# A change to a kernel

A Trainium2 kernel in raw Bass. Each change is traced through the code before it is run; then its result is given, and at the end why.

## The inputs

The reference program's inputs, by name, type and shape:

~~~text
L0_attn_hidden_states: float32 [4, 256, 512]
L0_attn_Wq: float32 [512, 4096]
L0_attn_bq: float32 [4096]
L0_attn_Wk: float32 [512, 4096]
L0_attn_bk: float32 [4096]
L0_attn_Wv: float32 [512, 4096]
L0_attn_bv: float32 [4096]
L0_attn_Wo: float32 [4096, 512]
L0_attn_bo: float32 [512]
L0_attn_gq: float32 [4096]
L0_attn_gk: float32 [4096]
L0_ffn_lora_A: float32 [8, 16, 512]
L0_ffn_lora_B: float32 [8, 512, 16]
L0_ffn_W: float32 [512, 512]
L0_ffn_bias: float32 [512]
L0_ffn_lora_weights: float32 [8]
L0_c: float32 [4, 512]
L0_wmod: float32 [512, 3072]
~~~

## The kernel

This version passes the check below. Parts that the changes do not touch are left out, as marked.

~~~python
import concourse.bass as bass
from concourse import mybir
from concourse.alu_op_type import AluOpType as ALU
from contextlib import ExitStack
F32 = mybir.dt.float32
F32R = mybir.dt.float32r
ACT = mybir.ActivationFunctionType
AX = mybir.AxisListType
B, S, D = 4, 256, 512
H, HD = 32, 128
INNER = H * HD
T = B * S
P = 128
KT = D // P
NT = T // P
QT = S // P
HALF = T // 2
NG = H // 2
UNITS = 2 * B
NU = NG * UNITS
LN_EPS, RMS_EPS = 1e-5, 1e-6
SOFTMAX_SCALE = HD ** -0.5
NR, RANK = 8, 16
LORA_SCALE = 2.0
PARTS = ((0, 0), (0, 1), (1, 0))
SA, CA, GA, SB, CB, GB = range(6)
LAST_PAIR = {0: (0, 1), 1: (2, 3), 2: (4, 5)}
def after(eng, sem, n):
    if isinstance(n, int) and n <= 0:
        return
    eng.wait_ge(sem, n)
# ... lines 32 to 36 left out
def adaln_block(nc, x, wq, bq, wk, bk, wv, bv, wo, bo, gq, gk, lora_a, lora_b, w_ffn, b_ffn,
                lora_w, c, wmod, out):
    ctx = ExitStack()
    with ctx:
        def sb(name, shape, dt=F32):
            return ctx.enter_context(nc.sbuf_tensor(name, shape, dt))
        def sem(name):
            return ctx.enter_context(nc.semaphore(name))
        qk_dram = nc.dram_tensor("qk_spill", [H, 2, P, T], F32, kind="Internal").ap()
        gate_dram = nc.dram_tensor("gate_rows", [2, B, D], F32, kind="Internal").ap()
        hT = [sb("hT_hi", [P, KT, T], F32R), sb("hT_lo", [P, KT, T], F32R)]
        attn = sb("attn", [P, NT, D])
        v = [sb("v_hi", [P, NT, 2 * HD], F32R), sb("v_lo", [P, NT, 2 * HD], F32R)]
        wv_raw = sb("wv_raw", [P, KT, 2 * HD])
        wvs = [sb("wv_hi", [P, KT, 2 * HD], F32R), sb("wv_lo", [P, KT, 2 * HD], F32R)]
        wo_raw = sb("wo_raw", [P, 2, D])
        wos = [sb("wo_hi", [P, 2, D], F32R), sb("wo_lo", [P, 2, D], F32R)]
        qk_raw = sb("qk_raw", [P, 2, 2, T])
        qks = [sb("qk_hi", [P, 2, 2, T], F32R), sb("qk_lo", [P, 2, 2, T], F32R)]
        prob = sb("prob", [P, 2, QT, S])
        pT = [sb("pT_hi", [P, 2, QT, S], F32R), sb("pT_lo", [P, 2, QT, S], F32R)]
        oT = [sb("oT_hi", [P, 2, T], F32R), sb("oT_lo", [P, 2, T], F32R)]
        rk = sb("rk", [P, T])
        wstage = sb("wstage", [P, 4096])
        ident = sb("ident", [P, P])
        ones = sb("ones", [P, P])
# ... lines 63 to 69 stand in the diff
        stats = sb("stats", [P, NT, 6])
        mv = sb("mv", [P, NT, 2])
        norm = sb("norm", [P, 4, NT])
        rms = sb("rms", [P, 4, 2 * NT])
        qscale = sb("qscale", [P, 2, NT])
        rowmax = sb("rowmax", [P, 2, QT])
        negmax = sb("negmax", [P, 2, QT])
        rowsum = sb("rowsum", [P, 2, QT])
        rowinv = sb("rowinv", [P, 2, QT])
        lora_coef = sb("lora_coef", [P, 2])
        gate_row = sb("gate_row", [B, 2, D])
        gate_sign = sb("gate_sign", [B, 2, D])
        w_raw = wstage[:, 0:2048].rearrange("p (j w k n) -> p j w k n", j=2, w=2, k=KT)
        ws = [t[:, :, :, 0:D].rearrange("p j w (k n) -> p j w k n", k=KT) for t in qks]
        square = attn[:, 0:4, :]
        sumsq = attn[:, 4:8, :]
        x_sb = qk_raw[:, :, :, :].rearrange("p j w t -> p (j w t)").rearrange("p (n d) -> p n d", n=NT)
        wmod_a = attn[:, :, :].rearrange("p n d -> p (n d)").rearrange("p (k m) -> p k m", k=KT)
        wmod_b = wstage[:, :].rearrange("p (k m) -> p k m", k=KT)
        h_tmp = [prob[:, n, :, :].rearrange("p q s -> p (q s)") for n in range(2)] + [
            rk[:, n * HALF:(n + 1) * HALF] for n in range(2)]
        ffn_raw = qk_raw[:, 0, :, :].rearrange("p w t -> p (w t)").rearrange("p (o d) -> p o d", o=KT)
        lora_a_raw = qk_raw[:, 1, 0, 0:D]
        lora_b_raw = qk_raw[:, 1, 0, D:2 * D]
        ffnT = [t[:, 0, :, :].rearrange("p w t -> p (w t)").rearrange("p (k o) -> p k o", k=KT) for t in qks]
        aT = [t[:, :, :].rearrange("p k n -> p (k n)")[:, 0:D] for t in wvs]
        bT = [t[:, :, :].rearrange("p k n -> p (k n)")[:, D:2 * D] for t in wvs]
# ... lines 97 to 101 left out
        bank = [ctx.enter_context(nc.psum_tensor(f"bank{i}", [P, 512], F32)) for i in range(8)]
        s_bank = [bank[0], bank[1]]
        pT_bank = [bank[2], bank[3]]
        o_bank = [bank[4], bank[5]]
        aux_bank = [bank[6], bank[7]]
        x_in = [sem(f"x_in{i}") for i in range(NT // 2)]
        small_in, mod_in = sem("small_in"), sem("mod_in")
# ... lines 109 to 116 stand in the diff
            sem("xn_ready"), sem("hT_mm"), sem("h_affine"), sem("hT_hi_ready"), sem("hT_lo_ready"))
        w_in = [sem("w_in0"), sem("w_in1")]
        w_hi, w_lo = sem("w_hi"), sem("w_lo")
        proj_mm, squared, summed, scaled = sem("proj_mm"), sem("squared"), sem("summed"), sem("scaled")
        spilled = [sem("spilled0"), sem("spilled1")]
        rms_mm, rms_var, rms_root, rms_cols = sem("rms_mm"), sem("rms_var"), sem("rms_root"), sem("rms_cols")
        rk_mm, rk_ready = sem("rk_mm"), sem("rk_ready")
        wv_in, wo_in, bo_in = sem("wv_in"), sem("wo_in"), sem("bo_in")
        wv_hi, wv_lo, wo_hi, wo_lo = sem("wv_hi_done"), sem("wv_lo_done"), sem("wo_hi_done"), sem("wo_lo_done")
        qk_in = [sem("qk_in0"), sem("qk_in1")]
        k_normed, qk_hi, qk_lo = sem("k_normed"), sem("qk_hi_done"), sem("qk_lo_done")
        score_mm, max_done, negmax_done, exp_done, inv_done, prob_ready = (
            sem("score_mm"), sem("max_done"), sem("negmax_done"), sem("exp_done"), sem("inv_done"), sem("prob_ready"))
        pT_mm, pT_hi, pT_lo = sem("pT_mm"), sem("pT_hi_done"), sem("pT_lo_done")
        o_mm, o_hi, o_lo = sem("o_mm"), sem("o_hi_done"), sem("o_lo_done")
        v_mm, v_hi, v_lo = sem("v_mm"), sem("v_hi_done"), sem("v_lo_done")
        wo_mm, attn_added = sem("wo_mm"), sem("attn_added")
        ffn_in, ffn_mm, ffn_hi, ffn_lo = sem("ffn_in"), sem("ffn_mm"), sem("ffn_hi"), sem("ffn_lo")
        gate_stored, gate_in, bias_in, x_again = (
            sem("gate_stored"), sem("gate_in"), sem("bias_in"), [sem(f"x_again{i}") for i in range(B)])
        gate_mm, lora_in = sem("gate_mm"), sem("lora_in")
        gate_ready, gate_w_in = sem("gate_ready"), sem("gate_w_in")
        attn_gated, x_under, last_gated, x_done = sem("attn_gated"), sem("x_under"), sem("last_gated"), sem("x_done")
        var2, root2, xn2, h2_mm, h2_affine, h2_hi, h2_lo = (
            sem("var2"), sem("root2"), sem("xn2"), sem("h2_mm"), sem("h2_affine"), sem("h2_hi"), sem("h2_lo"))
        hl_mm, hl_hi, hl_lo = sem("hl_mm"), sem("hl_hi"), sem("hl_lo")
        bias_gated, x_biased, out_mm, out_gated, out_ready, stored = (
            sem("bias_gated"), sem("x_biased"), sem("out_mm"), sem("out_gated"), sem("out_ready"), sem("stored"))
        x_tiles = x.rearrange("b (q p) d -> p (b q) d", p=P)
        out_tiles = out.rearrange("b (q p) d -> p (b q) d", p=P)
        wmod_t = wmod.rearrange("(k p) m -> p k m", p=P)
# ... lines 148 to 150 left out
        def at(ap, i):
            if isinstance(i, int):
                return ap[i]
            return ap[bass.ds(i, 1)].rearrange("o ... -> (o ...)") if len(ap.shape) == 1 else drop(ap[bass.ds(i, 1)])
        def drop(ap):
            names = "abcdefg"[:len(ap.shape) - 1]
            return ap.rearrange(f"o {' '.join(names)} -> (o {names[0]}) {' '.join(names[1:])}")
# ... lines 158 to 163 stand in the diff
                for w in range(2):
# ... lines 165 to 189 stand in the diff
                last = isinstance(g, int) and g == NG - 1
                if not last:
                    for j in range(2):
                        after(sp, qk_lo, 2 * (2 * g + j) + 2)
                        load_qk(g + 1, j)
                if isinstance(g, int) and g == 0:
                    after(sp, mod_ready, 4)
                    for i, m in enumerate((GA, GB)):
                        sp.dma_start(wmod_b[:, :, i * D:(i + 1) * D], wmod_t[:, :, m * D:(m + 1) * D]).then_inc(gate_w_in, 16)
                if last:
                    after(sp, gate_ready, 2)
                    sp.dma_start(gate_dram.rearrange("g b d -> b g d"), gate_row[:, :, :]).then_inc(gate_stored, 16)
                    sp.wait_ge(gate_stored, 16)
                    for g in range(2):
                        sp.dma_start(gates[:, g], gate_dram[g].rearrange("(a b) d -> a b d", a=1).to_broadcast([P, B, D])).then_inc(gate_in, 16)
            loop_peeled(sp, NG, pair_b)
            after(sp, qk_lo, 2 * (H - 1))
            sp.dma_start(ffn_raw, w_ffn.rearrange("(o p) d -> p o d", p=P)).then_inc(ffn_in, 16)
            after(sp, qk_lo, 2 * H)
            sp.dma_start(lora_a_raw, lora_a.rearrange("n r d -> (n r) d")).then_inc(lora_in, 16)
            for n in range(NR):
                sp.dma_start(lora_b_raw.rearrange("p (o n r) -> p o n r", n=NR, r=RANK)[:, :, n, :],
                             lora_b[n].rearrange("(o p) r -> p o r", p=P)).then_inc(lora_in, 16)
            after(sp, ffn_mm, 6)
            for t in range(0, NT, 2):
                sp.dma_start(x_sb[:, t:t + 2, :], x_tiles[:, t:t + 2, :]).then_inc(x_again[t // 2], 16)
            after(sp, wo_lo, NG)
            sp.dma_start(bias_bc, b_ffn.rearrange("(a d) -> a d", a=1).to_broadcast([P, D])).then_inc(bias_in, 16)
            for t in range(NT):
                after(sp, out_ready, t + 1)
                sp.dma_start(out_tiles[:, t, :], attn[:, t, :]).then_inc(stored, 16)
            sp.wait_ge(stored, 16 * NT)
        @block.gpsimd
        def _(pool):
            nc.gpsimd.memset(ones[:], 1.0).then_inc(ones_ready, 1)
            nc.gpsimd.memset(ident[:], 0.0).then_inc(ident_ready, 1)
            pool.wait_ge(ident_ready, 1)
            nc.gpsimd.affine_select(out=ident[:], in_=ident[:], compare_op=ALU.not_equal, fill=1.0, base=0,
# ... lines 228 to 230 left out
            def pair_a(g):
                for j in range(2):
                    h = 2 * g + j
                    for s in range(4):
                        after(pool, squared, 4 * h + s + 1)
                        after(pool, summed, 4 * h - 4 + s + 1)
                        if isinstance(g, int) and h == 0:
                            nc.gpsimd.tensor_copy(sumsq[:, s], square[:, s]).then_inc(summed, 1)
                        else:
                            nc.gpsimd.tensor_tensor(sumsq[:, s], sumsq[:, s], square[:, s], ALU.add).then_inc(summed, 1)
            def split_lo(dst, raw, hi, done):
                nc.gpsimd.tensor_tensor(dst, raw, hi.bitcast(F32), ALU.subtract).then_inc(done, 1)
# ... lines 243 to 250 stand in the diff
                after(pool, wv_hi, g + 1)
                split_lo(wvs[1][:, :, :], wv_raw[:, :, :], wvs[0][:, :, :], wv_lo)
            def lo_wo(g):
                after(pool, wo_hi, g + 1)
# ... lines 255 to 263 stand in the diff
                if not last:
                    after(pool, wv_lo, g + 1)
                    pool.dma_start(wv_raw[:, :, :], at(wv_t, g + 1)).then_inc(wv_in, 16)
                    norm_k(g + 1, 0)
                    lo_wv(g + 1)
                    lo_qk(g + 1, 0)
                lo_wo(g)
                if not last:
                    after(pool, wo_lo, g + 1)
                    pool.dma_start(wo_raw[:, :, :], at(wo_t, g + 1)).then_inc(wo_in, 16)
                    norm_k(g + 1, 1)
                    lo_qk(g + 1, 1)
            loop_peeled(pool, NG, pair_b)
            pool.wait_ge(gate_in, 32)
            for t in range(NT):
                pool.wait_ge(attn_added, 8 * (NG - 2) + t + 1)
                nc.gpsimd.tensor_tensor(attn[:, t], attn[:, t], gates[:, 0, t // QT], ALU.mult).then_inc(attn_gated, 1)
            for t in range(NT):
                pool.wait_ge(attn_gated, t + 1)
                pool.wait_ge(x_again[t // 2], 16)
                nc.gpsimd.tensor_tensor(attn[:, t], attn[:, t], x_sb[:, t], ALU.add).then_inc(x_under, 1)
            pool.wait_ge(bias_in, 16)
            for b in range(B):
                after(pool, x_biased, 2 * b - 2)
                nc.gpsimd.tensor_tensor(gb_bias[:, b % 2], gates[:, 1, b], bias_bc, ALU.mult).then_inc(bias_gated, 1)
                pool.wait_ge(bias_gated, b + 1)
                for t in (2 * b, 2 * b + 1):
                    pool.wait_ge(xn2, t + 1)
# ... lines 292 to 307 stand in the diff
                if n == 0:
                    act.wait_ge(mod_ready, 2)
                if n >= 4:
                    act.wait_ge(hT_lo_ready, n - 3)
                for i in range(2):
                    b = 2 * half + i
                    nc.scalar.activation(h_tmp[n % 4][:, i * S:(i + 1) * S], bank[n][:, i * S:(i + 1) * S], ACT.Identity,
                                         scale=mod1[:, 1, k, b:b + 1], bias=mod1[:, 0, k, b:b + 1]).then_inc(h_affine, 1)
            def pair_a(g):
                for j in range(2):
                    h = 2 * g + j
                    for s in range(4):
                        w = s // 2
                        after(act, proj_mm, 4 * h + s + 1)
                        after(act, summed, 4 * h - 4 + s + 1)
                        if s == 0:
                            after(act, vec_now_a, h + 1)
                        nc.scalar.activation(square[:, s], bank[4 * j + s][:, :], ACT.Square,
                                             bias=vec_now[:, j, w:w + 1]).then_inc(squared, 1)
            def hi_copy(dst, src, done):
                nc.scalar.activation(dst, src, ACT.Copy).then_inc(done, 1)
# ... lines 329 to 335 left out
                hi_copy(wos[0][:, :, :], wo_raw[:, :, :], wo_hi)
            def hi_qk(g, j, w):
                h = 2 * g + j
                if w:
                    after(act, k_normed, h + 1)
                else:
# ... lines 342 to 348 stand in the diff
                hi_copy(v[0][:, s, :], aux_bank[s % 2][:, 0:2 * HD], v_hi)
            def exp(g, u, i):
                b = i % B
                after(act, negmax_done, u + 1)
                after(act, pT_mm, u - 1)
                for q in range(QT):
                    t = QT * b + q
                    nc.scalar.activation(prob[:, i % 2, q, :], s_bank[i % 2][:, q * S:(q + 1) * S], ACT.Exp,
                                         scale=qscale[:, 0, t:t + 1], bias=negmax[:, i % 2, q:q + 1],
# ... lines 358 to 365 left out
                if b == 0:
                    after(act, vec_now_b, h + 1)
                nc.scalar.activation(oT[0][:, j, b * S:(b + 1) * S], o_bank[i % 2][:, 0:S], ACT.Identity,
                                     bias=vec_now[:, j, 4:5]).then_inc(o_hi, 1)
            def root(b):
                act.wait_ge(var2, b + 1)
# ... lines 372 to 382 stand in the diff
            for s in range(4, NT):
                hi_v(s, s)
            hi_qk(0, 1, 0)
            hi_qk(0, 1, 1)
            exp(0, 0, 0)
            exp(0, 1, 1)
            hi_pT(0, 0)
            exp(0, 2, 2)
            def pair_b(g):
                first, last = isinstance(g, int) and g == 0, isinstance(g, int) and g == NG - 1
                for i in range(UNITS):
# ... lines 394 to 398 left out
                    if i in (1, 2) and not last:
                        hi_qk(g + 1, 0, i - 1)
                    if i == 4:
                        hi_wo(g)
                    if i in (5, 6) and not last:
                        hi_qk(g + 1, 1, i - 5)
# ... lines 405 to 415 left out
                            root(i - B - 2)
            def hi_ffn(n):
                act.wait_ge(ffn_mm, n + 1)
                ps = aux_bank[n % 2]
                if n < 4:
                    hi_copy(ffnT[0][:, n, :], ps[:, :], ffn_hi)
# ... lines 422 to 428 stand in the diff
                for half in range(2):
                    n = 2 * b + half
                    act.wait_ge(h2_mm, n + 1)
                    after(act, h2_lo, n - 1)
                    for i in range(2):
                        k = 2 * half + i
                        nc.scalar.activation(h2_tmp[:, n % 2, i * S:(i + 1) * S], bank[half][:, i * S:(i + 1) * S],
                                             ACT.Identity, scale=mod2[:, 1, k, b:b + 1],
                                             bias=mod2[:, 0, k, b:b + 1]).then_inc(h2_affine, 1)
                    act.wait_ge(h2_affine, 2 * n + 2)
                    nc.scalar.activation(hT[0][:, 2 * half:2 * half + 2, b * S:(b + 1) * S],
                                         h2_tmp[:, n % 2, :].rearrange("p (k t) -> p k t", k=2), ACT.Copy).then_inc(h2_hi, 1)
            def hi_hl(b):
                act.wait_ge(hl_mm, b + 1)
                hi_copy(hlT[0][:, b * S:(b + 1) * S], bank[2 + b % 2][:, 0:S], hl_hi)
# ... lines 444 to 451 left out
        def _(dve):
            steps = [0]
            def link(ins):
                steps[0] += 1
                ins.then_inc(dve_step, 1)
                dve.wait_ge(dve_step, steps[0])
            def newton(y, var, tmp):
                link(nc.vector.tensor_tensor(tmp, y, y, ALU.mult))
# ... lines 460 to 494 stand in the diff
                after(dve, proj_mm, 4 * (h - 1))
                for w in range(2):
                    nc.vector.tensor_copy(ws[0][:, j, w], w_raw[:, j, w]).then_inc(w_hi, 1)
                for w in range(2):
                    after(dve, w_hi, 2 * h + w + 1)
                    nc.vector.tensor_tensor(ws[1][:, j, w], w_raw[:, j, w], ws[0][:, j, w].bitcast(F32),
                                            ALU.subtract).then_inc(w_lo, 1)
            def take_vectors(h, j, done):
                src = vec[:, :, h:h + 1] if isinstance(h, int) else vec[:, :, bass.ds(h, 1)]
                nc.vector.tensor_scalar(vec_now[:, j, :], src.rearrange("p a o -> p (a o)"), 1.0, None, ALU.mult).then_inc(done, 1)
            split_w(0, 0)
            modulation(mod1, bank[1], 0)
            dve.wait_ge(vec_mm, 1)
            nc.vector.tensor_copy(vec[:, :, :], bank[2][:, 0:5 * H].rearrange("p (a h) -> p a h", a=5)).then_inc(vec_ready, 1)
            dve.wait_ge(vec_ready, 1)
            for n in range(2 * KT):
                half, k = divmod(n, KT)
                dve.wait_ge(h_affine, 2 * n + 2)
                hi = hT[0][:, k, half * HALF:(half + 1) * HALF]
                nc.vector.tensor_copy(hi, h_tmp[n % 4]).then_inc(hT_hi_ready, 1)
                dve.wait_ge(hT_hi_ready, n + 1)
                nc.vector.tensor_tensor(hT[1][:, k, half * HALF:(half + 1) * HALF], h_tmp[n % 4], hi.bitcast(F32),
                                        ALU.subtract).then_inc(hT_lo_ready, 1)
            def pair_a(g):
                for j in range(2):
# ... lines 520 to 522 left out
                    elif not (isinstance(g, int) and g == NG - 1):
# ... lines 524 to 526 left out
                    after(dve, spilled[j], 32 * g)
                    after(dve, vec_now_a, h + 1)
                    for s in range(4):
                        w, half = divmod(s, 2)
                        after(dve, squared, 4 * h + s + 1)
                        nc.vector.tensor_scalar(qk_raw[:, j, w, half * HALF:(half + 1) * HALF], bank[4 * j + s][:, :],
                                                vec_now[:, j, w:w + 1], vec_now[:, j, 2 + w:3 + w],
                                                ALU.add, ALU.mult).then_inc(scaled, 1)
            loop_peeled(dve, NG, pair_a)
            def lo_v(n, s):
                after(dve, v_hi, n + 1)
                nc.vector.tensor_tensor(v[1][:, s, :], aux_bank[s % 2][:, 0:2 * HD], v[0][:, s, :].bitcast(F32),
                                        ALU.subtract).then_inc(v_lo, 1)
            for s in range(2):
                lo_v(s, s)
            dve.wait_ge(rms_mm, 1)
            nc.vector.tensor_scalar(rms[:, 0, :], bank[2][:, 0:2 * NT], 1.0 / INNER, RMS_EPS, ALU.mult, ALU.add).then_inc(rms_var, 1)
            dve.wait_ge(rms_root, 1)
            link(nc.vector.reciprocal(rms[:, 2, :], rms[:, 1, :]))
            newton(rms[:, 2, :], rms[:, 0, :], rms[:, 3, :]).then_inc(rms_cols, 1)
            dve.wait_ge(rms_cols, 1)
            nc.vector.tensor_scalar(qscale[:, 0, :], rms[:, 2, 0:NT], SOFTMAX_SCALE, None, ALU.mult)
            nc.vector.tensor_scalar(qscale[:, 1, :], rms[:, 2, 0:NT], -SOFTMAX_SCALE, None, ALU.mult)
            for s in range(2, 4):
                lo_v(s, s)
            dve.wait_ge(rk_mm, 1)
            for i in range(2):
                nc.vector.tensor_copy(rk[:, i * HALF:(i + 1) * HALF], bank[i][:, :]).then_inc(rk_ready, 1)
# ... lines 555 to 561 stand in the diff
                after(dve, score_mm, u + 1)
                nc.vector.tensor_reduce(rowmax[:, i % 2, :], s_bank[i % 2][:, :].rearrange("p (q s) -> p q s", q=QT),
                                        AX.X, ALU.max).then_inc(max_done, 1)
                after(dve, max_done, u + 1)
                nc.vector.tensor_tensor(negmax[:, i % 2, :], rowmax[:, i % 2, :], qscale[:, 1, QT * b:QT * (b + 1)],
                                        ALU.mult).then_inc(negmax_done, 1)
            def normalise(u, i):
                after(dve, exp_done, QT * (u + 1))
                nc.vector.reciprocal(rowinv[:, i % 2, :], rowsum[:, i % 2, :]).then_inc(inv_done, 1)
                after(dve, inv_done, u + 1)
                for q in range(QT):
                    last = nc.vector.tensor_scalar(prob[:, i % 2, q, :], prob[:, i % 2, q, :], rowinv[:, i % 2, q:q + 1],
                                                   None, ALU.mult)
                last.then_inc(prob_ready, 1)
            def lo_pT(u, i):
                after(dve, pT_hi, u + 1)
                nc.vector.tensor_tensor(pT[1][:, i % 2, :, :], pT_bank[i % 2][:, :].rearrange("p (k q) -> p k q", k=QT),
                                        pT[0][:, i % 2, :, :].bitcast(F32), ALU.subtract).then_inc(pT_lo, 1)
            def lo_o(u, i, h):
# ... lines 581 to 583 left out
                nc.vector.scalar_tensor_tensor(out=oT[1][:, j, b * S:(b + 1) * S], in0=o_bank[i % 2][:, 0:S],
                                               scalar=vec_now[:, j, 4:5], in1=oT[0][:, j, b * S:(b + 1) * S].bitcast(F32),
                                               op0=ALU.add, op1=ALU.subtract).then_inc(o_lo, 1)
            def add_attn(g, t):
                after(dve, wo_mm, 8 * g + t + 1)
                nc.vector.tensor_tensor(attn[:, t, :], aux_bank[t % 2][:, :], attn[:, t, :], ALU.add).then_inc(attn_added, 1)
            def residual(b):
                two = (2 * b, 2 * b + 1)
                for t in two:
                    dve.wait_ge(wo_mm, 8 * (NG - 1) + t + 1)
                    dve.wait_ge(x_under, t + 1)
                    nc.vector.tensor_tensor(x_sb[:, t, :], aux_bank[t % 2][:, :], gates[:, 0, b, :], ALU.mult).then_inc(last_gated, 1)
                for t in two:
                    dve.wait_ge(last_gated, t + 1)
                    nc.vector.tensor_tensor(x_sb[:, t, :], x_sb[:, t, :], attn[:, t, :], ALU.add).then_inc(x_done, 1)
                for t in two:
                    dve.wait_ge(x_done, t + 1)
                    last = nc.vector.bn_stats(stats[:, t, :], x_sb[:, t, :])
                link(last)
                for t in two:
                    last = nc.vector.bn_aggr(mv[:, t, :], stats[:, t, :])
                link(last)
                nc.vector.tensor_scalar(norm[:, 0, 2 * b:2 * b + 2], mv[:, 2 * b:2 * b + 2, 1], LN_EPS, None, ALU.add).then_inc(var2, 1)
            def normed(b):
                two = slice(2 * b, 2 * b + 2)
                dve.wait_ge(root2, b + 1)
                link(nc.vector.reciprocal(norm[:, 2, two], norm[:, 1, two]))
                link(newton(norm[:, 2, two], norm[:, 0, two], norm[:, 3, two]))
                for t in (2 * b, 2 * b + 1):
                    nc.vector.tensor_scalar(attn[:, t, :], x_sb[:, t, :], mv[:, t, 0:1], norm[:, 2, t:t + 1],
                                            ALU.subtract, ALU.mult).then_inc(xn2, 1)
            maxima(0, 0)
            maxima(1, 1)
            normalise(0, 0)
            normalise(1, 1)
# ... lines 619 to 625 stand in the diff
                    u = UNITS * g + i
                    if not (last and i + 1 >= UNITS):
                        lo_pT(u + 1, (i + 1) % UNITS)
                    if not (last and i + 3 >= UNITS):
                        maxima(u + 3, (i + 3) % UNITS)
                    if i < B and not first:
                        for t in (2 * i, 2 * i + 1):
# ... lines 633 to 639 left out
                    if i >= B and not last:
                        for s in (2 * (i - B), 2 * (i - B) + 1):
                            lo_v(8 * (g + 1) + s, s)
                    if first and i == B - 1:
                        modulation(mod2, aux_bank[0], 1)
                        dve.wait_ge(bo_in, 16)
# ... lines 646 to 654 left out
            def lo_ffn(n):
                ps = aux_bank[n % 2]
                dve.wait_ge(ffn_hi, n + 1)
                if n < 4:
                    nc.vector.tensor_tensor(ffnT[1][:, n, :], ps[:, :], ffnT[0][:, n, :].bitcast(F32), ALU.subtract).then_inc(ffn_lo, 1)
                elif n == 4:
                    nc.vector.tensor_tensor(aT[1], ps[:, :], aT[0].bitcast(F32), ALU.subtract).then_inc(ffn_lo, 1)
                else:
                    nc.vector.scalar_tensor_tensor(out=bT[1], in0=ps[:, :], scalar=lora_coef[:, 1:2], in1=bT[0].bitcast(F32),
                                                   op0=ALU.mult, op1=ALU.subtract).then_inc(ffn_lo, 1)
            def clamp_gates():
                for m in range(2):
                    ps = aux_bank[m][0:B, :]
                    dve.wait_ge(gate_mm, m + 1)
                    link(nc.vector.tensor_scalar(gate_sign[:, m, :], ps, 0.0, 2.0, ALU.is_ge, ALU.mult))
                    link(nc.vector.tensor_scalar(gate_sign[:, m, :], gate_sign[:, m, :], 1.0, None, ALU.subtract))
                    link(nc.vector.tensor_tensor(gate_row[:, m, :], ps, gate_sign[:, m, :], ALU.mult))
                    nc.vector.scalar_tensor_tensor(out=gate_row[:, m, :], in0=gate_row[:, m, :], scalar=0.25,
                                                   in1=gate_sign[:, m, :], op0=ALU.max, op1=ALU.mult).then_inc(gate_ready, 1)
            loop_peeled(dve, NG, pair_b)
            def lo_h2(b):
                for half in range(2):
                    n = 2 * b + half
                    dve.wait_ge(h2_hi, n + 1)
                    part = (slice(None), slice(2 * half, 2 * half + 2), slice(b * S, (b + 1) * S))
                    nc.vector.tensor_tensor(hT[1][part], h2_tmp[:, n % 2, :].rearrange("p (k t) -> p k t", k=2),
                                            hT[0][part].bitcast(F32), ALU.subtract).then_inc(h2_lo, 1)
            def lo_hl(b):
                dve.wait_ge(hl_hi, b + 1)
                nc.vector.tensor_tensor(hlT[1][:, b * S:(b + 1) * S], bank[2 + b % 2][:, 0:S],
                                        hlT[0][:, b * S:(b + 1) * S].bitcast(F32), ALU.subtract).then_inc(hl_lo, 1)
            def finish(b):
                for t in (2 * b, 2 * b + 1):
                    dve.wait_ge(out_mm, t + 1)
                    nc.vector.tensor_tensor(attn[:, t, :], bank[4 + t % 2][:, :], gates[:, 1, b, :], ALU.mult).then_inc(out_gated, 1)
                    dve.wait_ge(out_gated, t + 1)
                    dve.wait_ge(x_biased, t + 1)
                    nc.vector.tensor_tensor(attn[:, t, :], attn[:, t, :], x_sb[:, t, :], ALU.add).then_inc(out_ready, 1)
# ... lines 693 to 701 left out
                    finish(b - 1)
        @block.tensor
        def _(pe):
            mm = nc.tensor.matmul
            def product(out_, lhs, rhs, steps):
                n = len(steps) * len(PARTS)
                for i, (k, (a, b)) in enumerate([(k, p) for k in steps for p in PARTS]):
# ... lines 709 to 718 stand in the diff
            def mod_columns(ps, w, tiles=range(2 * KT)):
                for m in tiles:
                    for k in range(KT):
                        last = mm(ps[:, m * B:(m + 1) * B], w[:, k, m * P:(m + 1) * P], cT[:, k, :],
                                  start=k == 0, stop=k == KT - 1)
                return last
            def x_transposes(n):
                half, k = divmod(n, KT)
                pe.wait_ge(xn_ready, 4 * half + 4)
                for t in range(4):
                    last = nc.tensor.transpose(bank[n][:, t * P:(t + 1) * P], x_sb[:, 4 * half + t, k * P:(k + 1) * P], ident[:])
                last.then_inc(hT_mm, 1)
            pe.wait_ge(cT_ready, 1)
            pe.wait_ge(mod_in, 16)
            mod_columns(bank[1], wmod_a).then_inc(mod_mm, 1)
            x_transposes(0)
            pe.wait_ge(mod_ready, 2)
            x_transposes(1)
# ... lines 737 to 758 stand in the diff
                after(pe, wv_lo, g + 1)
                if s == 0 and isinstance(g, int) and g == 1:
                    pe.wait_ge(mod_ready, 4)
                if s < 2 and isinstance(g, int) and g == 0:
                    pe.wait_ge(scaled, 4 * H)
                elif s >= 2 or (isinstance(g, int) and g == 1):
                    after(pe, v_lo, n - 1)
                else:
                    after(pe, attn_added, 8 * (g - 2) + 6 + s + 1)
                product(aux_bank[s % 2][:, 0:2 * HD], lambda a, k: hT[a][:, k, s * P:(s + 1) * P],
# ... lines 769 to 776 stand in the diff
                values(0, s)
            pe.wait_ge(rms_cols, 1)
            for t in range(NT):
                last = mm(bank[t // 4][:, (t % 4) * P:(t % 4 + 1) * P], rms[:, 2, NT + t:NT + t + 1].to_broadcast([P, P]),
                          ident[:], start=True, stop=True)
            last.then_inc(rk_mm, 1)
            for s in range(4, NT):
                values(0, s)
            def scores(g, u, i):
                j, b = divmod(i, B)
                if b == 0:
                    after(pe, qk_lo, 2 * (2 * g + j) + 2)
                for q in range(QT):
                    rows = slice(b * S + q * P, b * S + (q + 1) * P)
                    last = product(s_bank[i % 2][:, q * S:(q + 1) * S], lambda a, _: qks[a][:, j, 0, rows],
                                   lambda a, _: qks[a][:, j, 1, b * S:(b + 1) * S], [0])
                last.then_inc(score_mm, 1)
            def transposes(u, i):
                after(pe, prob_ready, u + 1)
                after(pe, pT_lo, u - 1)
                for k in range(QT):
                    for q in range(QT):
                        last = nc.tensor.transpose(pT_bank[i % 2][:, k * S + q * P:k * S + (q + 1) * P],
                                                   prob[:, i % 2, q, k * P:(k + 1) * P], ident[:])
# ... lines 801 to 808 left out
            def project(g, t):
                after(pe, wo_lo, g + 1)
                after(pe, o_lo, 8 * g + B + t // 2 + 1)
                if isinstance(g, int) and g == NG - 1:
                    if t < 2:
                        pe.wait_ge(attn_added, 8 * (NG - 2) + 6 + t + 1)
                    else:
                        pe.wait_ge(last_gated, t - 1)
                elif isinstance(g, int) and g == NG - 2 and t >= 2:
# ... lines 818 to 825 left out
            def ffn_weights(n):
# ... lines 827 to 830 left out
                pe.wait_ge(attn_added, 8 * (NG - 2) + n + 1)
                for i in range(KT):
# ... lines 833 to 844 left out
            pe.wait_ge(rk_ready, 2)
# ... lines 846 to 849 left out
            def pair_b(g):
                first, last = isinstance(g, int) and g == 0, isinstance(g, int) and g == NG - 1
                for i in range(UNITS):
# ... lines 853 to 863 left out
                    if i < B and first:
                        if i == 0:
                            pe.wait_ge(mod_in, 32)
# ... lines 867 to 893 left out
            def lora_down(b):
                pe.wait_ge(h2_lo, 2 * b + 2)
                after(pe, hl_lo, b - 1)
                product(bank[2 + b % 2][:, 0:S], lambda a, k: aT[a][:, k * P:(k + 1) * P],
                        lambda a, k: hT[a][:, k, b * S:(b + 1) * S], range(KT)).then_inc(hl_mm, 1)
# ... lines 899 to 935 left out
~~~

## The check

Each version is built for the chip and then run in the instruction-level simulator with its race detector on. The run must end, and the outputs must be finite and agree with the reference within bounds. A version can fail by a data race, a semaphore race, a deadlock, NaN or inf, wrong values, a read of memory that it has not written, or a refusal by the build. The simulator fills memory that was never written with NaN and refuses most reads of bytes that still belong to an earlier tile.

## Change 1, to the kernel above

~~~diff
--- before.py
+++ after.py
@@ -63,7 +63,8 @@
         vec_rows = sb("vec_rows", [H, 5, HD])
         vec = sb("vec", [P, 5, H])
         vec_now = sb("vec_now", [P, 2, 5])
-        c_row = sb("c_row", [B, 3, D])
+        c_row = sb("c_row", [B, D])
+        silu = sb("silu", [P, 4, KT * B])
         cT = sb("cT", [P, KT, B])
         mod1 = sb("mod1", [P, 2, KT, B])
         mod2 = sb("mod2", [P, 2, KT, B])
@@ -109,8 +110,9 @@
         ident_ready, ones_ready = sem("ident_ready"), sem("ones_ready")
         dve_step = sem("dve_step")
         stat_ready, root_ready = sem("stat_ready"), sem("root_ready")
-        c_exp, c_ready, cT_mm, cT_ready = sem("c_exp"), sem("c_ready"), sem("cT_mm"), sem("cT_ready")
+        c_in, c_exp, cT_mm, cT_ready = sem("c_in"), sem("c_exp"), sem("cT_mm"), sem("cT_ready")
         vec_mm, vec_ready = sem("vec_mm"), sem("vec_ready")
+        coef_ready = sem("coef_ready")
         vec_now_a, vec_now_b = sem("vec_now_a"), sem("vec_now_b")
         mod_mm, mod_ready = sem("mod_mm"), sem("mod_ready")
         xn_ready, hT_mm, h_affine, hT_hi_ready, hT_lo_ready = (
@@ -158,6 +160,7 @@
         block = ctx.enter_context(nc.Block())
         @block.sync
         def _(sp):
+            sp.dma_start(wmod_a[:, :, :], wmod_t[:, :, 0:2 * D]).then_inc(mod_in, 16)
             for t in range(0, NT, 2):
                 sp.dma_start(x_sb[:, t:t + 2, :], x_tiles[:, t:t + 2, :]).then_inc(x_in[t // 2], 16)
             def load_w(h, j):
@@ -165,25 +168,26 @@
                     sp.dma_start(w_raw[:, j, w], at(w_t[w], h)).then_inc(w_in[j], 16)
             for j in range(2):
                 load_w(j, j)
+            def load_qk(g, j):
+                for w in (1, 0):
+                    sp.dma_start(qk_raw[:, j, w, :], at(qk_dram, 2 * g + j)[w]).then_inc(qk_in[j], 16)
             def pair_a(g):
                 for j in range(2):
                     h = 2 * g + j
                     if not (isinstance(g, int) and g == NG - 1):
                         after(sp, w_lo, 2 * h + 2)
                         load_w(h + 2, j)
+                    if isinstance(g, int) and h == H - 1:
+                        after(sp, spilled[0], 32 * NG)
+                        load_qk(0, 0)
                     for w in range(2):
                         after(sp, scaled, 4 * h + 2 * w + 2)
                         sp.dma_start(at(qk_dram, h)[w], qk_raw[:, j, w, :]).then_inc(spilled[j], 16)
             loop_peeled(sp, NG, pair_a)
+            after(sp, spilled[1], 32 * NG)
+            load_qk(0, 1)
             after(sp, w_lo, 2 * H)
             sp.dma_start(wmod_b[:, :, :], wmod_t[:, :, SB * D:(CB + 1) * D]).then_inc(mod_in, 16)
-            def load_qk(g, j):
-                for w in range(2):
-                    sp.dma_start(qk_raw[:, j, w, :], at(qk_dram, 2 * g + j)[w]).then_inc(qk_in[j], 16)
-            for j in range(2):
-                after(sp, spilled[j], 32 * NG)
-            for j in range(2):
-                load_qk(0, j)
             after(sp, rms_mm, 1)
             sp.dma_start(attn[:, :, :], bo.rearrange("(a b d) -> a b d", a=1, b=1).to_broadcast([P, NT, D])).then_inc(bo_in, 16)
             def pair_b(g):
@@ -243,8 +247,8 @@
             def norm_k(g, j):
                 after(pool, qk_in[j], 32 * (g + 1))
                 nc.gpsimd.tensor_tensor(qk_raw[:, j, 1, :], qk_raw[:, j, 1, :], rk[:, :], ALU.mult).then_inc(k_normed, 1)
-            def lo_qk(g, j):
-                for w in range(2):
+            def lo_qk(g, j, parts=(0, 1)):
+                for w in parts:
                     after(pool, qk_hi, 2 * (2 * g + j) + w + 1)
                     split_lo(qks[1][:, j, w, :], qk_raw[:, j, w, :], qks[0][:, j, w, :], qk_lo)
             def lo_wv(g):
@@ -255,9 +259,10 @@
                 split_lo(wos[1][:, :, :], wo_raw[:, :, :], wos[0][:, :, :], wo_lo)
             lo_wv(0)
             loop_peeled(pool, NG, pair_a)
-            lo_qk(0, 0)
-            pool.wait_ge(rk_ready, 2)
+            lo_qk(0, 0, (0,))
+            pool.wait_ge(k_normed, 1)
             norm_k(0, 1)
+            pool.wait_ge(qk_lo, 2)
             lo_qk(0, 1)
             def pair_b(g):
                 last = isinstance(g, int) and g == NG - 1
@@ -292,16 +297,16 @@
                     nc.gpsimd.tensor_tensor(x_sb[:, t], x_sb[:, t], gb_bias[:, b % 2], ALU.add).then_inc(x_biased, 1)
         @block.scalar
         def _(act):
-            act.dma_start(c_row[:, 0, :], c).then_inc(small_in, 16)
+            act.dma_start(c_row[:, :], c).then_inc(c_in, 16)
             for i, a in enumerate((bq, bk, gq, gk, bv)):
                 act.dma_start(vec_rows[:, i, :], a.rearrange("(h n) -> h n", n=HD)).then_inc(small_in, 16)
             lw = lora_w.rearrange("(n a b) -> n a b", a=1, b=1)
             act.dma_start(lora_coef[:, 0:1], lw.to_broadcast([NR, RANK, 1])).then_inc(small_in, 16)
-            act.dma_start(wmod_a[:, :, :], wmod_t[:, :, 0:2 * D]).then_inc(mod_in, 16)
-            act.wait_ge(small_in, 112)
-            nc.scalar.activation(c_row[:, 1, :], c_row[:, 0, :], ACT.Exp, scale=-1.0).then_inc(c_exp, 1)
-            act.wait_ge(stat_ready, 1)
-            nc.scalar.activation(norm[:, 1, :], norm[:, 0, :], ACT.Sqrt).then_inc(root_ready, 1)
+            act.wait_ge(cT_mm, 1)
+            nc.scalar.activation(silu[:, 1, :], bank[0][:, 0:KT * B], ACT.Exp, scale=-1.0).then_inc(c_exp, 1)
+            for half in range(2):
+                act.wait_ge(stat_ready, half + 1)
+                nc.scalar.activation(norm[:, 1, 4 * half:4 * half + 4], norm[:, 0, 4 * half:4 * half + 4], ACT.Sqrt).then_inc(root_ready, 1)
             for n in range(2 * KT):
                 half, k = divmod(n, KT)
                 act.wait_ge(hT_mm, n + 1)
@@ -342,7 +347,7 @@
                     after(act, qk_in[j], 32 * (g + 1))
                 after(act, score_mm, 4 * (h - 1))
                 if isinstance(g, int) and g == 0:
-                    act.wait_ge(proj_mm, 4 * H)
+                    act.wait_ge(proj_mm, 4 * (H - 1 + j))
                 hi_copy(qks[0][:, j, w, :], qk_raw[:, j, w, :], qk_hi)
             def hi_v(n, s):
                 after(act, v_mm, n + 1)
@@ -372,11 +377,11 @@
                 nc.scalar.activation(norm[:, 1, 2 * b:2 * b + 2], norm[:, 0, 2 * b:2 * b + 2], ACT.Sqrt).then_inc(root2, 1)
             hi_wv(0)
             loop_peeled(act, NG, pair_a)
+            hi_qk(0, 0, 0)
             for s in range(2):
                 hi_v(s, s)
             act.wait_ge(rms_var, 1)
             nc.scalar.activation(rms[:, 1, :], rms[:, 0, :], ACT.Sqrt).then_inc(rms_root, 1)
-            hi_qk(0, 0, 0)
             for s in range(2, 4):
                 hi_v(s, s)
             hi_qk(0, 0, 1)
@@ -422,7 +427,7 @@
                 elif n == 4:
                     hi_copy(aT[0], ps[:, :], ffn_hi)
                 else:
-                    act.wait_ge(dve_step, 1)
+                    act.wait_ge(coef_ready, 1)
                     nc.scalar.activation(bT[0], ps[:, :], ACT.Copy, scale=lora_coef[:, 1:2]).then_inc(ffn_hi, 1)
             loop_peeled(act, NG, pair_b)
             def affine(b):
@@ -460,35 +465,38 @@
                 link(nc.vector.tensor_tensor(tmp, tmp, var, ALU.mult))
                 link(nc.vector.tensor_scalar(tmp, tmp, -0.5, 1.5, ALU.mult, ALU.add))
                 return nc.vector.tensor_tensor(y, y, tmp, ALU.mult)
-            dve.wait_ge(small_in, 112)
-            link(nc.vector.tensor_scalar(lora_coef[:, 1:2], lora_coef[:, 0:1], LORA_SCALE, None, ALU.mult))
             dve.wait_ge(c_exp, 1)
-            link(nc.vector.tensor_scalar(c_row[:, 1, :], c_row[:, 1, :], 1.0, None, ALU.add))
-            link(nc.vector.reciprocal(c_row[:, 2, :], c_row[:, 1, :]))
-            nc.vector.tensor_tensor(c_row[:, 1, :], c_row[:, 0, :], c_row[:, 2, :], ALU.mult).then_inc(c_ready, 1)
-            for t in range(NT):
-                if t % 2 == 0:
-                    dve.wait_ge(x_in[t // 2], 16)
-                last = nc.vector.bn_stats(stats[:, t, :], x_sb[:, t, :])
-            link(last)
-            for t in range(NT):
-                last = nc.vector.bn_aggr(mv[:, t, :], stats[:, t, :])
-            link(last)
-            link(nc.vector.tensor_scalar(norm[:, 0, :], mv[:, :, 1], LN_EPS, None, ALU.add))
-            nc.vector.tensor_copy(norm[:, 3, :], mv[:, :, 0]).then_inc(stat_ready, 1)
-            dve.wait_ge(cT_mm, 1)
-            nc.vector.tensor_copy(cT[:, :, :], bank[0][:, 0:KT * B].rearrange("p (k b) -> p k b", k=KT)).then_inc(cT_ready, 1)
-            dve.wait_ge(root_ready, 1)
-            link(nc.vector.reciprocal(norm[:, 2, :], norm[:, 1, :]))
-            link(newton(norm[:, 2, :], norm[:, 0, :], norm[:, 3, :]))
-            for t in range(NT):
-                nc.vector.tensor_scalar(x_sb[:, t, :], x_sb[:, t, :], mv[:, t, 0:1], norm[:, 2, t:t + 1],
-                                        ALU.subtract, ALU.mult).then_inc(xn_ready, 1)
+            link(nc.vector.tensor_copy(silu[:, 0, :], bank[0][:, 0:KT * B]))
+            link(nc.vector.tensor_scalar(silu[:, 2, :], silu[:, 1, :], 1.0, None, ALU.add))
+            link(nc.vector.reciprocal(silu[:, 3, :], silu[:, 2, :]))
+            nc.vector.tensor_tensor(cT[:, :, :].rearrange("p k b -> p (k b)"), silu[:, 0, :], silu[:, 3, :],
+                                    ALU.mult).then_inc(cT_ready, 1)
+            dve.wait_ge(small_in, 96)
+            nc.vector.tensor_scalar(lora_coef[:, 1:2], lora_coef[:, 0:1], LORA_SCALE, None, ALU.mult).then_inc(coef_ready, 1)
             def modulation(dst, ps, n):
                 cols = ps[:, 0:2 * KT * B].rearrange("p (m k b) -> p m k b", m=2, k=KT)
                 dve.wait_ge(mod_mm, n + 1)
                 nc.vector.tensor_copy(dst[:, 0], cols[:, 0]).then_inc(mod_ready, 1)
                 nc.vector.tensor_scalar(dst[:, 1], cols[:, 1], 1.0, None, ALU.add).then_inc(mod_ready, 1)
+            def start_norm(half):
+                four = slice(4 * half, 4 * half + 4)
+                for t in range(4 * half, 4 * half + 4):
+                    if t % 2 == 0:
+                        dve.wait_ge(x_in[t // 2], 16)
+                    last = nc.vector.bn_stats(stats[:, t, :], x_sb[:, t, :])
+                link(last)
+                for t in range(4 * half, 4 * half + 4):
+                    last = nc.vector.bn_aggr(mv[:, t, :], stats[:, t, :])
+                link(last)
+                nc.vector.tensor_scalar(norm[:, 0, four], mv[:, four, 1], LN_EPS, None, ALU.add).then_inc(stat_ready, 1)
+                dve.wait_ge(root_ready, half + 1)
+                link(nc.vector.reciprocal(norm[:, 2, four], norm[:, 1, four]))
+                link(newton(norm[:, 2, four], norm[:, 0, four], norm[:, 3, four]))
+                for t in range(4 * half, 4 * half + 4):
+                    nc.vector.tensor_scalar(x_sb[:, t, :], x_sb[:, t, :], mv[:, t, 0:1], norm[:, 2, t:t + 1],
+                                            ALU.subtract, ALU.mult).then_inc(xn_ready, 1)
+            for half in range(2):
+                start_norm(half)
             def split_w(g, j):
                 h = 2 * g + j
                 after(dve, w_in[j], 32 * (g + 1))
@@ -555,7 +563,12 @@
             dve.wait_ge(qk_in[0], 32)
             dve.wait_ge(rk_ready, 2)
             nc.vector.tensor_tensor(qk_raw[:, 0, 1, :], qk_raw[:, 0, 1, :], rk[:, :], ALU.mult).then_inc(k_normed, 1)
-            for s in range(4, NT):
+            for s in range(4, 6):
+                lo_v(s, s)
+            dve.wait_ge(qk_hi, 2)
+            nc.vector.tensor_tensor(qks[1][:, 0, 1, :], qk_raw[:, 0, 1, :], qks[0][:, 0, 1, :].bitcast(F32),
+                                    ALU.subtract).then_inc(qk_lo, 1)
+            for s in range(6, NT):
                 lo_v(s, s)
             def maxima(u, i):
                 b = i % B
@@ -619,7 +632,6 @@
             lo_pT(0, 0)
             maxima(2, 2)
             normalise(2, 2)
-            dve.wait_ge(bo_in, 16)
             def pair_b(g):
                 first, last = isinstance(g, int) and g == 0, isinstance(g, int) and g == NG - 1
                 for i in range(UNITS):
@@ -709,10 +721,11 @@
                     last = mm(out_, lhs(a, k), rhs(b, k), start=i == 0, stop=i == n - 1)
                 return last
             pe.wait_ge(ident_ready, 2)
-            pe.wait_ge(c_ready, 1)
+            pe.wait_ge(c_in, 16)
             for k in range(KT):
-                last = nc.tensor.transpose(bank[0][:, k * B:(k + 1) * B], c_row[:, 1, k * P:(k + 1) * P], ident[0:B, 0:B])
+                last = nc.tensor.transpose(bank[0][:, k * B:(k + 1) * B], c_row[:, k * P:(k + 1) * P], ident[0:B, 0:B])
             last.then_inc(cT_mm, 1)
+            pe.wait_ge(small_in, 96)
             for i in range(5):
                 last = nc.tensor.transpose(bank[2][:, i * H:(i + 1) * H], vec_rows[:, i, :], ident[0:H, 0:H])
             last.then_inc(vec_mm, 1)
@@ -737,22 +750,25 @@
             pe.wait_ge(vec_ready, 1)
             for n in range(2, 2 * KT):
                 x_transposes(n)
-            pe.wait_ge(hT_lo_ready, 2 * KT)
             def pair_a(g):
                 for j in range(2):
                     h = 2 * g + j
                     for w in range(2):
                         after(pe, w_lo, 2 * h + w + 1)
                         after(pe, scaled, 4 * (h - 2) + 2 * w + 2)
-                        for k in range(KT):
-                            for i, (a, b) in enumerate(PARTS):
-                                for half in range(2):
-                                    done = k == KT - 1 and i == len(PARTS) - 1
-                                    last = mm(bank[4 * j + 2 * w + half][:, :], ws[a][:, j, w, k, :],
-                                              hT[b][:, k, half * HALF:(half + 1) * HALF],
-                                              start=k == 0 and i == 0, stop=done)
-                                    if done:
-                                        last.then_inc(proj_mm, 1)
+                        steps = [(k, i, half) for k in range(KT) for i in range(len(PARTS)) for half in range(2)]
+                        if isinstance(g, int) and h == 0:
+                            steps.sort(key=lambda step: step[2])
+                        for k, i, half in steps:
+                            a, b = PARTS[i]
+                            if isinstance(g, int) and h == 0 and w == 0:
+                                pe.wait_ge(hT_lo_ready, KT * half + k + 1)
+                            done = k == KT - 1 and i == len(PARTS) - 1
+                            last = mm(bank[4 * j + 2 * w + half][:, :], ws[a][:, j, w, k, :],
+                                      hT[b][:, k, half * HALF:(half + 1) * HALF],
+                                      start=k == 0 and i == 0, stop=done)
+                            if done:
+                                last.then_inc(proj_mm, 1)
             loop_peeled(pe, NG, pair_a)
             def values(g, s):
                 n = 8 * g + s
@@ -769,8 +785,9 @@
                         lambda b, k: wvs[b][:, k, :], range(KT)).then_inc(v_mm, 1)
             for s in range(2):
                 values(0, s)
-            pe.wait_ge(summed, 4 * H)
             for t in range(2 * NT):
+                if t % 4 == 0:
+                    pe.wait_ge(summed, 4 * (H - 1) + t // 4 + 1)
                 last = mm(bank[2][:, t:t + 1], sumsq[:, t // 4, (t % 4) * P:(t % 4 + 1) * P], ones[:, 0:1], start=True, stop=True)
             last.then_inc(rms_mm, 1)
             for s in range(2, 4):
~~~

### Trace

1. Hunks in diff order.
   - Buffers: `c_row` shrinks to [B, D]; `silu` [P,4,16] is new.
   - Semaphores: `c_ready` goes, `c_in` and `coef_ready` come.
   - SP: the `wmod_a` load moves here; `load_qk(0,0)` moves before the last spill; K is loaded before Q; `load_qk(0,1)` and `wmod_b` follow the loop.
   - Pool: `lo_qk` gets `parts`; (0,0,1) leaves Pool; waits become `k_normed` 1 and `qk_lo` 2.
   - ACT: silu exp from bank[0], square roots by half, `hi_qk` threshold `4 * (H - 1 + j)`, earlier `hi_qk(0,0,0)`, `coef_ready` in `hi_ffn`.
   - DVE: silu in columns, `start_norm` by half, the low part of K head 0, one `bo_in` wait removed.
   - PE: raw c transposed, `small_in` 96, per-k `hT_lo_ready` waits with head 0 sorted by half, per-s `summed` waits.

2. Small loads. `c_in` gets 16 from one DMA. `small_in` gets five vectors plus `lora_coef`, 6*16 = 96; the old 112 included c. PE waits 96 before the `vec_rows` transposes and DVE waits 96 before `lora_coef`. The counts agree.

3. Silu. PE writes columns k*4..k*4+3 of bank[0], 16 in all, and increments `cT_mm`. ACT waits 1, reads those 16 into `silu[:, 1]`, and increments `c_exp`. DVE waits `c_exp` before reading bank[0]. Could the two reads meet in one bank, which the Trainium skill's PSUM page says is a collision even for reads? The DVE read follows completion of the ACT read, so no. DVE then fills slot 0, slot 2 = slot 1 + 1, slot 3 = reciprocal, each under `link`. The product c/(1+exp(-c)) lands in `cT` in (k b) order, matching the bank. `x_transposes(0)` overwrites bank[0] only after `cT_ready`, which follows both reads. Every silu slot is written before its read.

4. `lora_coef[:, 1:2]` is no longer linked. Does a DVE reader see it stale? ACT waits `coef_ready` 1 before `bT[0]` and then increments `ffn_hi`; DVE waits `ffn_hi` n+1 in `lo_ffn` before its own read at n=5. The chain covers the same-engine read too.

5. `start_norm`. Half 0: x_in[0], x_in[1], stats for t 0..3 linked, aggregates linked, `norm[:, 0, 0:4]` with `stat_ready` 1. ACT takes the root and raises `root_ready` to 1; DVE waits for it, so its unlinked norm[0] write is complete before `newton` reads it. Reciprocal and newton are linked, then `xn_ready` reaches 4. Half 1 takes columns 4:8, `stat_ready` 2, `root_ready` 2, `xn_ready` 8. ACT meets both stat waits before its affine loop and nothing on DVE before half 1 needs an affine result. PE wants `4*half+4`, hence 4 then 8. While PE transposes tiles 0..3, DVE writes only tiles 4..7. No cycle, no overlap.

6. `wmod_a` goes into attn at the start of SP; PE waits `mod_in` 16. Could `wmod_b` supply those increments? It needs `w_lo` 64, whose late splits wait on `proj_mm`, issued by PE after the `mod_in` 16 wait. It is ordered. Its target `wstage` is free once `w_lo` is 64.

7. Head 0 on PE. The blanket wait for 8 is gone. Sorted steps for w=0: half 0, k=0..3 wait 1,2,3,4; half 1, k=0..3 wait 5,6,7,8. DVE raises `hT_lo_ready` after writing low part n = 4*half+k, with the high part awaited before. Each matmul's tile exists. Head 0 w=1 follows value 8. Banks: half 0 uses bank[0], formerly transpose n=0, whose affine reads precede lo_ready 1. Half 1 uses bank[1], n=1, before value 5. w=1 uses banks 2 and 3 after 8. Head 1 uses 4..7, also after 8. Each bank has one open group, with its start at k=0,i=0. `proj_mm` rises at half 0 then half 1, matching s=0,1. Middle heads keep the (k,i,half) order; last head likewise.

8. ACT can now square bank[0] while PE fills bank[1]; different banks. `square` aliases `wmod_a`, whose PE reads came before. DVE overwrites `x_sb` by `scaled` only after `squared`, after `proj_mm`, after all transposes in PE order, which the Trainium skill gives as program order for matmul completion.

9. Early reload. At h=31 SP waits `spilled[0]` 32*16 = 512, meaning every even head has left `qk_raw[:,0]`, including qk_dram[0]. The reload touches j=0 only; head 31's work uses j=1. `load_qk(0,1)` waits `spilled[1]` 512. Consumers wait `qk_in` 32, both halves, so K before Q changes nothing.

10. `hi_qk(0,0,w)` waits `proj_mm` 4*31 = 124, heads 0..30 finished. `ws[..][:,0]` aliases `qks[..][:,0]` and was last read by head 30; head 31 reads j=1. For j=1 the wait is 128. Does the ACT move cause a cycle? `qk_in[0]` needs only SP and head 30's spills, so no.

11. `qk_lo` now has two writers. Pool does Q of head 0 after `qk_hi` 1; DVE does K after `qk_hi` 2. Can a wait of 2 pass with one part missing? Each contributes one, and Pool's next increments come only after `pool.wait_ge(qk_lo, 2)`, so 2 needs both. PE and SP waits are at 2 or above; no printed wait wants 1. DVE's `qks[1][:,0,1]` overwrites weights released by the 124 behind `qk_hi`.

12. Order there: DVE raises `k_normed` to 1; ACT does hi_qk(0,0,1), then hi_v(4..7); DVE lo_v(4), lo_v(5), wait `qk_hi` 2, lo_v(6), lo_v(7). PE's values(0,7) wants `v_lo` 6, met by lo_v(5). It runs through. Pool's `k_normed` 1 is met only by DVE, after DVE had `rk_ready` 2, so rk is complete for `norm_k(0,1)`.

13. RMS. The `summed` waits at t=0,4,8,12 are 125,126,127,128; `sumsq[:, t//4]` receives head 31's sum at 124+s+1. Is bank[2] free of head 30's readers? values(0,0) already waited `scaled` 128 on PE, and scaled follows squared. `rms_mm` still follows 128, so the `bo` load over attn is safe.

14. The removed `bo_in` wait: DVE still executes `dve.wait_ge(bo_in, 16)` in `pair_b(0)` at i=3. Printed attention adds at i<B require `not first`. The remaining body lines are left out; any adds for i>=B follow i=3. Space falls by 4096-256 bytes and semaphores rise by one.

15. Forecast: no fault found. The riskiest new accesses are head 0's matmuls into banks 0 and 1 before all of hT is ready, closed by `pe.wait_ge(hT_lo_ready, KT * half + k + 1)`; next is the shared `qk_lo`, closed by `pool.wait_ge(qk_lo, 2)`. A pass is expected, with a little doubt from left-out lines.

Verdict before the run: it passes the check (chance of passing: 88 in 100).

### Result

The version passed the check.

## Why change 1 passed

A near version failed with a semaphore race:

~~~text
SemaphoreRace: Activation (I-721) waits for semaphore $152 k_normed >= 1, which can be met by DVE (I-1494) (incremented it to 1) and also by Pool (I-390) (incremented it to 2): on hardware the wait may pass after either.
~~~

From that version to this one:

~~~diff
--- before.py
+++ after.py
@@ -261,6 +261,7 @@
             loop_peeled(pool, NG, pair_a)
             lo_qk(0, 0, (0,))
-            pool.wait_ge(rk_ready, 2)
+            pool.wait_ge(k_normed, 1)
             norm_k(0, 1)
+            pool.wait_ge(qk_lo, 2)
             lo_qk(0, 1)
             def pair_b(g):
~~~

The easiest place to break is the start of the attention phase, where `k_normed` has two incrementers: DVE for K of head 0, and Pool through `norm_k(0, 1)`. ACT's `hi_qk(0, 0, 1)` waits `k_normed` >= 1 and means DVE's increment.

In the kernel before the change, Pool ran the whole `lo_qk(0, 0)` first. Its second part waits `qk_hi` >= 2, and ACT raises that only after passing `k_normed` >= 1. Pool's increment was therefore late by construction. The change leaves Pool only `lo_qk(0, 0, (0,))`, which needs `qk_hi` >= 1, so that protection goes.

`pool.wait_ge(k_normed, 1)` replaces it: Pool adds its increment only after DVE's. It also covers `rk`, since DVE waits `rk_ready` 2 before its multiply.

The near version waits `rk_ready` there, which does not order Pool after DVE. The message names exactly this: the ACT wait, DVE's increment and Pool's. The message shows what the rule forbids: an increment that a wait did not count, and by which it could also be met, must be ordered after that wait or after the increments that the wait counted.

The near version also lacks `pool.wait_ge(qk_lo, 2)`. From the code, Pool's Q part of head 1 could then supply the second `qk_lo` while DVE's K part is missing. The message does not show this, and that line's removal alone was not run.

On a chip. No chip run of this version is shown, and a pass in the simulator leaves that open.

The trace in hindsight. The forecast was right. Step 11 closed the shared `qk_lo` correctly: Pool and DVE add one each, and Pool's next increments follow its wait for 2. Step 12 is the deciding one, but for Pool it tested only the `k_normed` wait and `rk`. It did not ask whether Pool's own increment could meet ACT's `k_normed` >= 1, the fault of the near version, though the line it cites also closes that. Step 15 ranked the `hT_lo_ready` waits as riskiest and did not name `k_normed`. Step 14 rests partly on left-out lines of DVE's `pair_b`; the pass settles its `bo_in` doubt for the checker.

To carry over. When part of an engine's work moves to another engine, list every wait on each semaphore that both now increment. Check that a wait dropped with the moved work was not what kept the later increment behind the earlier one.
